# A change to a kernel

A Trainium2 kernel in raw Bass. Each change is traced through the code before it is run; then its result is given, and at the end why.

## The inputs

From the reference program:

~~~python
kernel_name = 'mk_recurrent_d1_jaxref_r8_6560c7'
~~~

The reference program's inputs, by name, type and shape:

~~~text
L0_attn_x: float32 [8, 512, 128]
L0_attn_Wq: float32 [8, 128, 128]
L0_attn_bq: float32 [8, 128]
L0_attn_Wk: float32 [8, 128, 128]
L0_attn_bk: float32 [8, 128]
L0_attn_Wv: float32 [8, 128, 128]
L0_attn_bv: float32 [8, 128]
L0_attn_Wo: float32 [8, 128, 128]
L0_attn_bo: float32 [8, 128]
L0_attn_g1: float32 [8, 128]
L0_attn_be1: float32 [8, 128]
L0_attn_g2: float32 [8, 128]
L0_attn_be2: float32 [8, 128]
L0_attn_W1: float32 [8, 128, 512]
L0_attn_c1: float32 [8, 512]
L0_attn_W2: float32 [8, 512, 128]
L0_attn_c2: float32 [8, 128]
L0_attn_gf: float32 [128]
L0_attn_bef: float32 [128]
L0_ffn_ln_g: float32 [128]
L0_ffn_ln_b: float32 [128]
L0_ffn_bn_g: float32 [128]
L0_ffn_bn_b: float32 [128]
L0_ffn_bn_mean: float32 [128]
L0_ffn_bn_var: float32 [128]
L0_ffn_Wr: float32 [128, 8]
L0_ffn_br: float32 [8]
L0_ffn_W_down: float32 [8, 128, 64]
L0_ffn_b_down: float32 [8, 64]
L0_ffn_W_up: float32 [8, 64, 128]
L0_ffn_b_up: float32 [8, 128]
~~~

## The kernel

This version passes the check below. Parts that the changes do not touch are left out, as marked.

~~~python
import concourse.bass as bass
from concourse import mybir
from contextlib import ExitStack
P = 128
EPS = 1e-5
DEN_EPS = 1e-6
def build(nc, x, Wq, bq, Wk, bk, Wv, bv, Wo, bo, g1, be1, g2, be2, W1, c1, W2, c2, gf, bef,
          ln_g, ln_b, bn_g, bn_b, bn_mean, bn_var, Wr, br, W_down, b_down, W_up, b_up, out):
    F32 = mybir.dt.float32
    F32R = mybir.dt.float32r
    I32 = mybir.dt.int32
    ALU = mybir.AluOpType
    ACT = mybir.ActivationFunctionType
    AX = mybir.AxisListType
    SEQS, S, D = x.shape
    L = Wq.shape[0]
    F = W1.shape[2]
    FC = F // P
# ... lines 19 to 25 left out
    with ExitStack() as ctx:
# ... lines 27 to 36 left out
        mean_mat = sb("mean_mat", [P, P], F32R)
        ones = sb("ones", [P, P])
        eps_col = sb("eps_col", [P, 1])
# ... lines 40 to 45 left out
        NVEC = 7 * L + FC * L + 6
        R_C1 = 7 * L
        R_FFN = R_C1 + FC * L
        cols = sb("cols", [P, NVEC])
        NLV = 7 + FC
# ... lines 51 to 54 left out
        z_hi = sb("z_hi", [P, SEQS, S], F32R)
# ... lines 56 to 58 left out
        raw_w2 = sb("raw_w2", [P, FC, D])
# ... lines 60 to 76 left out
        w2_sum = sb("w2_sum", [P, FC])
        w2_c = sb("w2_c", [P, FC, D])
        w2_hi = sb("w2_hi", [P, FC, D], F32R)
        w2_lo = sb("w2_lo", [P, FC, D], F32R)
# ... lines 81 to 86 left out
        c1_f = sb("c1_f", [P, FC])
        colb = sb("colb", [P, FC + 2])
        cb2 = sb("cb2", [P, 1])
# ... lines 90 to 103 left out
        sq1 = sb("sq1", [P, S])
        sq1_hi = sb("sq1_hi", [P, S], F32R)
        sq1_lo = sb("sq1_lo", [P, S], F32R)
        sq2 = sb("sq2", [P, S])
        sq2_hi = sb("sq2_hi", [P, S], F32R)
        sq2_lo = sb("sq2_lo", [P, S], F32R)
        lnv1 = sb("lnv1", [P, S])
        lnv2 = sb("lnv2", [P, S])
        rstd1 = sb("rstd1", [P, S])
        rstd2 = sb("rstd2", [P, S])
# ... lines 114 to 116 left out
        z2 = sb("z2", [P, S])
        hid = sb("hid", [P, FC, S])
        hid_hi = sb("hid_hi", [P, FC, S], F32R)
        hid_lo = sb("hid_lo", [P, FC, S], F32R)
# ... lines 121 to 126 left out
        up_ps = [ps(f"up_ps{i}", [P, S]) for i in range(2)]
        down_ps = ps("down_ps", [P, S])
        names = """pool_waited sp_waited x_in vec_in row_in fold_in const_ready
            kv_ps kvblk kvt_sb att_fold ffn_fold wqkv_split cg2_split wo_ready w1_split ffnw_split
            sq1hi_s sq1lo_s sq2hi_s sq2lo_s hid_hi_s hid_lo_s
# ... lines 132 to 136 left out
            den_ps den_sb rden_s qn att_done sq1_s var1 lnv1_s rstd1_s z1_s z1hi_s z1lo_s
            up gelu down sq2_s var2 lnv2_s rstd2_s z2_s z2hi_s state
# ... lines 139 to 151 left out
        ATT_STEPS, FFN_STEPS = 7, 7
        def dve_fold_att_first(dve, l, wait_free):
            a = l * ATT_STEPS
            dve.wait_ge(s["raw_loaded"], l * LOADS + LOADS)
            if wait_free:
                dve.wait_ge(s["attb_ps"], l)
                dve.wait_ge(s["attb_ready"], l * 5)
                dve.wait_ge(s["wqkv_split"], l * 2)
                dve.wait_ge(s["cg2_split"], l * 2)
            nc.vector.tensor_scalar(lv_a[:, :], layer_vecs[:, l, :], 1.0, None, ALU.mult).then_inc(s["att_fold"], 1)
            nc.vector.reduce_sum(wo_sum[:, :], raw_att[:, 3, :], AX.X).then_inc(s["att_fold"], 1)
            dve.wait_ge(s["att_fold"], a + 1)
            nc.vector.tensor_tensor(bo_be2[:, :], lv_a[:, V_BO:V_BO + 1], lv_a[:, V_BE2P:V_BE2P + 1],
                                    ALU.add).then_inc(s["att_fold"], 1)
            dve.wait_ge(s["att_fold"], a + 2)
            nc.vector.tensor_scalar(wo_sum[:, :], wo_sum[:, :], 1.0 / D, None,
                                    ALU.mult).then_inc(s["att_fold"], 1)
            nc.vector.tensor_scalar(be2_bc[:, :], ones[:, :], lv_a[:, V_BE2P:V_BE2P + 1], None,
                                    ALU.mult).then_inc(s["att_fold"], 1)
            nc.vector.tensor_scalar(fold_att[:, :], raw_att[:, 0:3, :], lv_a[:, V_G2P:V_G2P + 1], None,
                                    ALU.mult).then_inc(s["att_fold"], 1)
            nc.vector.tensor_scalar(fold_cg2[:, :], centre[:, :], lv_a[:, V_G2P:V_G2P + 1], None,
                                    ALU.mult).then_inc(s["att_fold"], 1)
        def dve_split_wqkv(dve, l, wait_free):
# ... lines 176 to 179 left out
            nc.vector.tensor_copy(wqkv_hi[:, :], fold_att[:, :]).then_inc(s["wqkv_split"], 1)
            dve.wait_ge(s["wqkv_split"], l * 2 + 1)
            nc.vector.tensor_tensor(wqkv_lo[:, :], fold_att[:, :], wqkv_hi[:, :].bitcast(F32),
                                    ALU.subtract).then_inc(s["wqkv_split"], 1)
        def dve_split_cg2(dve, l, wait_free):
            dve.wait_ge(s["att_fold"], l * ATT_STEPS + 7)
            if wait_free:
                dve.wait_ge(s["att_done"], l * SEQS)
            nc.vector.tensor_copy(cg2_hi[:, :], fold_cg2[:, :]).then_inc(s["cg2_split"], 1)
            dve.wait_ge(s["cg2_split"], l * 2 + 1)
            nc.vector.tensor_tensor(cg2_lo[:, :], fold_cg2[:, :], cg2_hi[:, :].bitcast(F32),
                                    ALU.subtract).then_inc(s["cg2_split"], 1)
        def dve_fold_wo(dve, l, wait_free):
# ... lines 193 to 195 left out
            nc.vector.tensor_scalar(wo_c[:, :], raw_att[:, 3, :], wo_sum[:, :], None,
                                    ALU.subtract).then_inc(s["wo_ready"], 1)
        def dve_fold_att_biases(dve, l, wait_free):
# ... lines 199 to 206 left out
            nc.vector.tensor_scalar(bkv1_bc[:, 0:D], BIAS[:, 0:D], 1.0, None, ALU.add).then_inc(s["attb_ready"], 1)
            nc.vector.tensor_copy(bkv1_bc[:, D:2 * D], BIAS[:, D:2 * D]).then_inc(s["attb_ready"], 1)
            nc.vector.tensor_copy(colb[:, :], COLB[:, 1:3 + FC]).then_inc(s["attb_ready"], 1)
            nc.vector.tensor_scalar(bq_f[:, 0:1], COLB[:, 0:1], lv_a[:, V_BQ:V_BQ + 1], None,
                                    ALU.add).then_inc(s["attb_ready"], 1)
            nc.vector.tensor_scalar(bq_f[:, 1:2], COLB[:, 0:1], lv_a[:, V_BQ:V_BQ + 1], 1.0,
                                    ALU.add, ALU.add).then_inc(s["attb_ready"], 1)
        def dve_fold_ffn_first(dve, l, wait_free):
            f = l * FFN_STEPS
# ... lines 216 to 220 left out
            nc.vector.tensor_scalar(lv_f[:, :], layer_vecs[:, l, :], 1.0, None, ALU.mult).then_inc(s["ffn_fold"], 1)
            nc.vector.reduce_sum(w2_sum[:, :], raw_w2[:, :, :], AX.X).then_inc(s["ffn_fold"], 1)
            dve.wait_ge(s["ffn_fold"], f + 1)
            nc.vector.tensor_tensor(c2_be1[:, :], lv_f[:, V_C2:V_C2 + 1], lv_f[:, V_BE1:V_BE1 + 1],
                                    ALU.add).then_inc(s["ffn_fold"], 1)
            dve.wait_ge(s["ffn_fold"], f + 2)
            nc.vector.tensor_scalar(w2_sum[:, :], w2_sum[:, :], 1.0 / D, None,
                                    ALU.mult).then_inc(s["ffn_fold"], 1)
            nc.vector.tensor_scalar(fold_w1[:, :], raw_w1[:, :], lv_f[:, V_G1:V_G1 + 1], None,
                                    ALU.mult).then_inc(s["ffn_fold"], 1)
            nc.vector.tensor_scalar(fold_cg1[:, :], centre[:, :], lv_f[:, V_G1:V_G1 + 1], None,
                                    ALU.mult).then_inc(s["ffn_fold"], 1)
            dve.wait_ge(s["ffn_fold"], f + 4)
            nc.vector.tensor_tensor(w2_c[:, :, :], raw_w2[:, :, :],
                                    w2_sum[:, :].unsqueeze(2).to_broadcast([P, FC, D]),
                                    ALU.subtract).then_inc(s["ffn_fold"], 1)
        def dve_split_w1(dve, l, wait_free):
            dve.wait_ge(s["ffn_fold"], l * FFN_STEPS + 5)
            if wait_free:
                dve.wait_ge(s["up"], l * SEQS * FC)
            nc.vector.tensor_copy(w1_hi[:, :], fold_w1[:, :]).then_inc(s["w1_split"], 1)
            dve.wait_ge(s["w1_split"], l * 2 + 1)
            nc.vector.tensor_tensor(w1_lo[:, :], fold_w1[:, :], w1_hi[:, :].bitcast(F32),
                                    ALU.subtract).then_inc(s["w1_split"], 1)
        def dve_split_ffn(dve, l, wait_free):
            dve.wait_ge(s["ffn_fold"], l * FFN_STEPS + 7)
# ... lines 247 to 251 left out
            nc.vector.tensor_tensor(cg1_lo[:, :], fold_cg1[:, :], cg1_hi[:, :].bitcast(F32),
                                    ALU.subtract).then_inc(s["ffnw_split"], 1)
            dve.wait_ge(s["ffnw_split"], l * 4 + 2)
            nc.vector.tensor_tensor(w2_lo[:, :, :], w2_c[:, :, :], w2_hi[:, :, :].bitcast(F32),
                                    ALU.subtract).then_inc(s["ffnw_split"], 1)
        def dve_fold_c1(dve, l, wait_free):
            dve.wait_ge(s["attb_ready"], l * 5 + 5)
            if wait_free:
                dve.wait_ge(s["gelu"], l * SEQS * FC)
            nc.vector.tensor_tensor(c1_f[:, :], colb[:, 1:1 + FC], lv_f[:, V_C1:V_C1 + FC],
                                    ALU.add).then_inc(s["c1_ready"], 1)
        def dve_fold_cb2(dve, l, wait_free):
            if wait_free:
                dve.wait_ge(s["sq2_s"], l * SEQS)
                dve.wait_ge(s["z2_s"], l * SEQS)
            nc.vector.tensor_copy(cb2[:, :], colb[:, 1 + FC:2 + FC]).then_inc(s["cb2_ready"], 1)
        def pe_fold_biases(pe, l, wait_free):
# ... lines 269 to 276 left out
            pe.wait_ge(s["ffn_fold"], l * FFN_STEPS + 3)
            for j in range(FC):
                nc.tensor.matmul(COLB[:, 2 + j:3 + j], raw_w1[:, j * P:(j + 1) * P], lv_f[:, V_BE1:V_BE1 + 1],
                                 start=True, stop=True)
            nc.tensor.matmul(COLB[:, 2 + FC:3 + FC], centre[:, :], c2_be1[:, :],
# ... lines 282 to 309 left out
        with nc.Block() as block:
            @block.sync
            def _(sp):
# ... lines 313 to 316 left out
                sp.dma_start(vec_rows[R_C1:R_C1 + FC * L, :],
# ... lines 318 to 336 left out
            def _(pool):
# ... lines 338 to 341 left out
                nc.gpsimd.memset(eps_col[:, :], EPS).then_inc(c, 1)
# ... lines 343 to 354 left out
                nc.gpsimd.tensor_tensor(centre[:, :], ident[:, :], mean_f32[:, :], ALU.subtract).then_inc(c, 1)
                nc.gpsimd.memset(kv1[:, :, 2 * D:2 * D + 1], 1.0).then_inc(c, 1)
                nc.gpsimd.tensor_copy(mean_mat[:, :], mean_f32[:, :]).then_inc(c, 1)
            @block.scalar
            def _(act):
                act.wait_ge(s["const_ready"], 13)
                act.wait_ge(s["stats"], SEQS * TT)
                nc.scalar.activation(std_x[:, :], mv[:, :, 1], ACT.Sqrt, bias=eps_col[:, :]).then_inc(s["rstd_x"], 1)
                act.wait_ge(s["stats"], SEQS * TT + 2)
                nc.scalar.activation(t_x[:, :], t_x[:, :], ACT.Sqrt, bias=eps_col[:, :]).then_inc(s["rstd_x"], 1)
                act.wait_ge(s["cols_ready"], 1)
                nc.scalar.activation(bn_v[:, 0:1], cols[:, R_FFN + 5:R_FFN + 6], ACT.Sqrt, bias=eps_col[:, :]).then_inc(s["rstd_x"], 1)
                for b in range(SEQS):
                    act.wait_ge(s["zin_ps"], b + 1)
                    nc.scalar.activation(z_hi[:, b, :], kv_ps[b % 2][:, :, :], ACT.Identity).then_inc(s["zin_hi"], 1)
                    act.wait_ge(s["zff_ps"], b + 1)
                    nc.scalar.activation(zf_fm[:, b, :], up_ps[b % 2][:, :], ACT.Identity,
                                         scale=cols[:, R_FFN:R_FFN + 1], bias=cols[:, R_FFN + 1:R_FFN + 2],
                                         accum_out=zf_sum[:, b:b + 1]).then_inc(s["zff"], 1)
                act.wait_ge(s["logit"], 3)
                nc.scalar.activation(lg_e[:, :], lg[:, :], ACT.Exp, bias=r_cols[:, 0:1],
                                     accum_out=r_cols[:, 1:2]).then_inc(s["softmax_e"], 1)
                act.wait_ge(s["gate_bc_r"], 1)
                for b in range(SEQS):
                    act.wait_ge(s["eh_ps"], b + 1)
                    act.wait_ge(e_in[b % 2], 64 * (b // 2 + 1))
                    nc.scalar.activation(e_hid[:, b % 2, :], q_ps[0:HID, :] if b % 2 else att_ps[0:HID, :], ACT.Relu,
                                         bias=eb_down[:, b % 2:b % 2 + 1]).then_inc(s["eh"], 1)
                    act.wait_ge(s["ey"], b + 1)
                    nc.scalar.activation(gate_tm[:, b, :, :], e_y[:, b % 2, :], ACT.Silu,
                                         scale=gate_bc[:, b:b + 1]).then_inc(s["gated"], 1)
            @block.tensor
            def _(pe):
# ... lines 388 to 390 left out
                for b in range(SEQS):
                    pe.wait_ge(s["xn"], 8 * b + 8)
                    if b >= 2:
                        pe.wait_ge(s["state"], b - 1)
# ... lines 395 to 400 left out
                    for t in range(TT):
                        last = nc.tensor.transpose(up_ps[b % 2][:, t * P:(t + 1) * P],
# ... lines 403 to 406 left out
                nc.tensor.matmul(down_ps[0:SEQS, 0:E], z_bn[:, :], wr_sb[:, :], start=True, stop=True).then_inc(s["logit_ps"], 1)
# ... lines 408 to 410 left out
                nc.tensor.matmul(down_ps[:, 0:SEQS], ones[0:SEQS, :], gate_d[:, :], start=True, stop=True).then_inc(s["gate_ps"], 1)
                pe.wait_ge(s["gate_bc_r"], 1)
                for b in range(SEQS):
# ... lines 414 to 419 left out
                    for t in range(TT):
                        last = nc.tensor.matmul(up_ps[b % 2][:, t * P:(t + 1) * P], e_hid[:, b % 2, t * P:(t + 1) * P],
# ... lines 422 to 424 left out
            def _(dve):
# ... lines 426 to 436 left out
                nc.vector.tensor_tensor(t_x[:, :], r_x[:, :], r_x[:, :], ALU.mult).then_inc(s["fstd"], 1)
                dve.wait_ge(s["fstd"], 1)
                nc.vector.tensor_tensor(t_x[:, :], t_x[:, :], mv[:, :, 1], ALU.mult).then_inc(s["stats"], 1)
# ... lines 440 to 442 left out
                nc.vector.tensor_tensor(r_f[:, :], t_x[:, :], r_x[:, :], ALU.mult).then_inc(s["fstd"], 1)
# ... lines 444 to 453 left out
                nc.vector.tensor_copy(layer_vecs[:, 0:L, V_C1:V_C1 + FC],
                                      cols[:, R_C1:R_C1 + FC * L].rearrange("p (l j) -> p l j", l=L)).then_inc(s["lv_ready"], 1)
# ... lines 456 to 465 left out
                for b in range(SEQS):
                    if b >= 2:
                        dve.wait_ge(s["zff_ps"], b - 1)
                    for t in range(TT):
                        i = b * TT + t
                        nc.vector.tensor_scalar(xn_tm[:, b % 2, t * D:(t + 1) * D], x_tm[:, b, t, :], mv[:, i, 0:1],
                                                r_x[:, i:i + 1], ALU.subtract, ALU.mult).then_inc(s["xn"], 1)
                        nc.vector.tensor_scalar(zf_tm[:, b % 2, t * D:(t + 1) * D], x_tm[:, b, t, :], mv[:, i, 0:1],
                                                r_f[:, i:i + 1], ALU.subtract, ALU.mult).then_inc(s["xn"], 1)
                    if b >= 1:
                        c = b - 1
                        dve.wait_ge(s["zin_hi"], c + 1)
                        nc.vector.tensor_tensor(z_lo[:, c, :], kv_ps[c % 2][:, :, :], z_hi[:, c, :].bitcast(F32),
                                                ALU.subtract).then_inc(s["state"], 1)
                c = SEQS - 1
                dve.wait_ge(s["zin_hi"], c + 1)
                nc.vector.tensor_tensor(z_lo[:, c, :], kv_ps[c % 2][:, :, :], z_hi[:, c, :].bitcast(F32),
                                        ALU.subtract).then_inc(s["state"], 1)
# ... lines 484 to 488 left out
                nc.vector.tensor_scalar(z_bn[:, :], zf_sum[:, :], 1.0 / S, None, ALU.mult).then_inc(ch, 1)
                dve.wait_ge(ch, 2)
                nc.vector.tensor_scalar(z_bn[:, :], z_bn[:, :], cols[:, R_FFN + 4:R_FFN + 5], bn_v[:, 1:2],
                                        ALU.subtract, ALU.mult).then_inc(ch, 1)
                dve.wait_ge(ch, 3)
                nc.vector.tensor_scalar(z_bn[:, :], z_bn[:, :], cols[:, R_FFN + 2:R_FFN + 3],
                                        cols[:, R_FFN + 3:R_FFN + 4], ALU.mult, ALU.add).then_inc(ch, 1)
                lgs = s["logit"]
                dve.wait_ge(s["logit_ps"], 1)
                nc.vector.tensor_tensor(lg[:, :], down_ps[0:SEQS, 0:E], br_bc[:, :], ALU.add).then_inc(lgs, 1)
                dve.wait_ge(lgs, 1)
                nc.vector.reduce_max(r_cols[:, 2:3], lg[:, :], AX.X).then_inc(lgs, 1)
                dve.wait_ge(lgs, 2)
                nc.vector.tensor_scalar(r_cols[:, 0:1], r_cols[:, 2:3], -1.0, None, ALU.mult).then_inc(lgs, 1)
                dve.wait_ge(s["softmax_e"], 1)
                nc.vector.reciprocal(r_cols[:, 3:4], r_cols[:, 1:2]).then_inc(lgs, 1)
                dve.wait_ge(lgs, 4)
                nc.vector.tensor_scalar(lg_e[:, :], lg_e[:, :], r_cols[:, 3:4], None, ALU.mult).then_inc(lgs, 1)
                dve.wait_ge(lgs, 5)
                pm = s["pmax_r"]
                nc.vector.reduce_max(r_cols[:, 4:5], lg_e[:, :], AX.X).then_inc(pm, 1)
                dve.wait_ge(pm, 1)
                nc.vector.tensor_scalar(gate_d[:, :], ident[0:SEQS, 0:SEQS], r_cols[:, 4:5], None, ALU.mult).then_inc(pm, 2)
                nc.vector.tensor_scalar(lg[:, :], lg_e[:, :], r_cols[:, 4:5], None, ALU.is_equal).then_inc(lgs, 1)
                dve.wait_ge(lgs, 6)
                nc.vector.tensor_tensor(lg[:, :], lg[:, :], expert_m8[:, :], ALU.mult).then_inc(lgs, 1)
                dve.wait_ge(lgs, 7)
                nc.vector.tensor_reduce(r_cols[:, 5:6], lg[:, :], AX.X, ALU.min).then_inc(lgs, 1)
                dve.wait_ge(lgs, 8)
                nc.vector.tensor_scalar(expert_i[:, :], r_cols[:, 5:6], float(E), None, ALU.add).then_inc(s["routed"], 1)
                dve_fold_att_biases(dve, 0, False)
                dve.wait_ge(s["attb_ready"], 5)
                nc.vector.tensor_copy(cb1[:, :], colb[:, 0:1]).then_inc(s["cb1_ready"], 1)
                dve_fold_c1(dve, 0, False)
                dve_fold_cb2(dve, 0, False)
                dve.wait_ge(s["gate_ps"], 1)
                nc.vector.tensor_copy(gate_bc[:, :], down_ps[:, 0:SEQS]).then_inc(s["gate_bc_r"], 1)
                for b in range(SEQS):
                    dve.wait_ge(s["ey_ps"], b + 1)
                    dve.wait_ge(e_in[b % 2], 64 * (b // 2 + 1))
                    if b >= 2:
                        dve.wait_ge(s["gated"], b - 1)
                    nc.vector.tensor_tensor(e_y[:, b % 2, :].rearrange("p (t d) -> p t d", d=D),
                                            up_ps[b % 2][:, :].rearrange("p (t d) -> p t d", d=D),
                                            eb_up[:, b % 2, :].unsqueeze(1).to_broadcast([P, TT, D]),
                                            ALU.add).then_inc(s["ey"], 1)
        def three_pass(dst, w_hi, w_lo, a_hi, a_lo, start, stop):
            nc.tensor.matmul(dst, w_hi, a_hi, start=start, stop=False)
            nc.tensor.matmul(dst, w_lo, a_hi, start=False, stop=False)
            return nc.tensor.matmul(dst, w_hi, a_lo, start=False, stop=stop)
        def is_unit(u):
            return not isinstance(u, int) or 0 <= u < UNITS
        def after_first(u):
            return not isinstance(u, int) or u > 0
        def is_layer(l):
            return not isinstance(l, int) or l < L
        def pe_kv(pe, u, b):
            pe.wait_ge(s["state"], u + 1)
            if after_first(u):
                pe.wait_ge(s["kv_biased"], u * 2)
            for t in range(TT):
                a_hi, a_lo = z_hi[:, b, t * P:(t + 1) * P], z_lo[:, b, t * P:(t + 1) * P]
                dst = kv_ps[t // 2][:, t % 2, :]
                nc.tensor.matmul(dst, a_hi, wqkv_hi[:, D:3 * D], start=True, stop=False)
                nc.tensor.matmul(dst, a_hi, wqkv_lo[:, D:3 * D], start=False, stop=False)
                last = nc.tensor.matmul(dst, a_lo, wqkv_hi[:, D:3 * D], start=False, stop=True)
                if t % 2:
                    last.then_inc(s["kvproj"], 1)
        def pe_q(pe, u, b):
            if after_first(u):
                pe.wait_ge(s["qphi"], u)
            three_pass(q_ps[:, :], wqkv_hi[:, 0:D], wqkv_lo[:, 0:D], z_hi[:, b, :], z_lo[:, b, :],
                       True, True).then_inc(s["qproj"], 1)
        def pe_kv_ksum(pe, u):
            pe.wait_ge(s["kphi"], u + 1)
            if after_first(u):
                pe.wait_ge(s["kvo_sb"], u)
            for t in range(TT):
                last = nc.tensor.matmul(KV_KSUM, k_phi[:, t, :], kv1[:, t, D:2 * D + 1], start=(t == 0), stop=(t == TT - 1))
            last.then_inc(s["kv_ps"], 1)
        def pe_kv_transpose(pe, u):
            pe.wait_ge(s["kvblk"], u + 1)
            nc.tensor.transpose(KVT, kv_blk[:, :], ident[:, :]).then_inc(s["kvt_ps"], 1)
        def pe_kvo_den(pe, u):
# ... lines 573 to 580 stand in the diff
                pe.wait_ge(s["z1_s"], u)
            three_pass(att_ps[:, :], cg2_hi[:, :], cg2_lo[:, :], z_hi[:, b, :], z_lo[:, b, :], True, False)
# ... lines 583 to 607 stand in the diff
                three_pass(up_ps[j % 2][:, :], w1_hi[:, j * P:(j + 1) * P], w1_lo[:, j * P:(j + 1) * P],
                           z1_hi[:, b % 2, :], z1_lo[:, b % 2, :], True, True).then_inc(s["up"], 1)
        def pe_down(pe, u, b):
            if after_first(u):
                pe.wait_ge(s["z2_s"], u)
            three_pass(down_ps[:, :], cg1_hi[:, :], cg1_lo[:, :], z1_hi[:, b % 2, :], z1_lo[:, b % 2, :], True, False)
            for j in range(FC):
                pe.wait_ge(s["hid_lo_s"], u * FC + j + 1)
                last = three_pass(down_ps[:, :], w2_hi[:, j, :], w2_lo[:, j, :], hid_hi[:, j, :], hid_lo[:, j, :],
                                  False, j == FC - 1)
            last.then_inc(s["down"], 1)
        def pe_period(pe, l, b):
            p = l * SEQS + b
            att, ffn, ln1, ln2, proj = is_unit(p), is_unit(p - 2), is_unit(p - 1), is_unit(p - 3), is_unit(p + 1)
            if ffn:
                if b == 2:
                    pe.wait_ge(s["w1_split"], l * 2 + 2)
                pe_up(pe, p - 2, b)
            if att:
                if b == SEQS - 1:
# ... lines 628 to 639 stand in the diff
                pe_kv(pe, p + 1, (b + 1) % SEQS)
            if att:
                if b == 0:
                    pe.wait_ge(s["wo_ready"], l + 1)
                pe_kvo_den(pe, p)
            if proj:
                pe_q(pe, p + 1, (b + 1) % SEQS)
            if ffn:
                if b == 2:
                    pe.wait_ge(s["ffnw_split"], l * 4 + 4)
                pe_down(pe, p - 2, b)
            if att:
                if b == 0:
                    pe.wait_ge(s["cg2_split"], l * 2 + 2)
                pe_att(pe, p, b)
            if b == SEQS - 2 and is_layer(l + 1):
                pe_fold_biases(pe, l + 1, True)
        def act_period(act, l, b):
            p = l * SEQS + b
            att, ffn, ln1, ln2, proj = is_unit(p), is_unit(p - 2), is_unit(p - 1), is_unit(p - 3), is_unit(p + 1)
            u, v = p - 2, p - 3
            if ffn:
                if b == 2:
                    act.wait_ge(s["c1_ready"], l + 1)
                for j in range(FC):
                    act.wait_ge(s["up"], u * FC + j + 1)
                    if after_first(u):
                        act.wait_ge(s["hid_lo_s"], (u - 1) * FC + j + 1)
# ... lines 668 to 689 stand in the diff
                act.wait_ge(s["den_sb"], p + 1)
                if after_first(p):
                    act.wait_ge(s["qn"], p)
                nc.scalar.activation(rden[:, :], den[:, :], ACT.Exp, scale=-1.0).then_inc(s["rden_s"], 1)
            if proj:
                act.wait_ge(s["kmin"], p + 2)
                if after_first(p + 1):
                    act.wait_ge(s["kphi"], p + 1)
                nc.scalar.activation(k_exp[:, :, :], k_min[:, :, :], ACT.Exp, bias=neg1_col[:, :]).then_inc(s["kexp"], 1)
                act.wait_ge(s["qmin"], p + 2)
                if after_first(p + 1):
                    act.wait_ge(s["qphi"], p + 1)
                nc.scalar.activation(q_exp[:, :], q_min[:, :], ACT.Exp).then_inc(s["qexp"], 1)
            nc.scalar.preload_act_table_set("gelu_and_others")
            if ffn:
                act.wait_ge(s["down"], u + 1)
                if b == 2:
                    act.wait_ge(s["cb2_ready"], l + 1)
                if after_first(u):
                    act.wait_ge(s["sq2lo_s"], u)
                nc.scalar.activation(sq2[:, :], down_ps[:, :], ACT.Square, bias=cb2[:, :]).then_inc(s["sq2_s"], 1)
            if att:
                act.wait_ge(s["att_done"], p + 1)
                if b == 0:
                    act.wait_ge(s["cb1_ready"], l + 1)
                if after_first(p):
                    act.wait_ge(s["sq1lo_s"], p)
                nc.scalar.activation(sq1[:, :], att_ps[:, :], ACT.Square, bias=cb1[:, :]).then_inc(s["sq1_s"], 1)
        def dve_kv_bias(dve, u):
            if after_first(u):
                dve.wait_ge(s["kv_ps"], u)
            for i in range(2):
                dve.wait_ge(s["kvproj"], u * 2 + i + 1)
# ... lines 723 to 728 stand in the diff
            nc.vector.tensor_scalar(k_min[:, :, :], kv1[:, :, 0:D], 1.0, None, ALU.min).then_inc(s["kmin"], 1)
        def dve_q_min(dve, u):
            dve.wait_ge(s["qproj"], u + 1)
# ... lines 732 to 742 stand in the diff
            if after_first(u):
                dve.wait_ge(s["qn"], u)
            nc.vector.scalar_tensor_tensor(q_phi[:, :], q_ps[:, :], bq_f[:, 1:2], q_exp[:, :],
                                           ALU.add, ALU.max).then_inc(s["qphi"], 1)
        def dve_blocks(dve, u):
            dve.wait_ge(s["kv_ps"], u + 1)
            if after_first(u):
                dve.wait_ge(s["den_ps"], u)
            nc.vector.tensor_scalar(ksum_blk[:, :], head_mask[:, :], KV_KSUM[:, D:D + 1], None, ALU.mult).then_inc(s["ksumblk"], 1)
            nc.vector.tensor_tensor(kv_blk[:, :], KV_KSUM[:, 0:D], head_mask[:, :], ALU.mult).then_inc(s["kvblk"], 1)
        def dve_kvt(dve, u):
            dve.wait_ge(s["kvt_ps"], u + 1)
            if after_first(u):
                dve.wait_ge(s["kvo_ps"], u)
            nc.vector.tensor_copy(kvT_blk[:, :], KVT).then_inc(s["kvt_sb"], 1)
        def dve_kvo(dve, u):
            dve.wait_ge(s["kvo_ps"], u + 1)
            if after_first(u):
                dve.wait_ge(s["att_done"], u)
            nc.vector.tensor_copy(kvo[:, :], KVO).then_inc(s["kvo_sb"], 1)
        def dve_period(dve, l, b):
            p = l * SEQS + b
            att, ffn, ln1, ln2, proj = is_unit(p), is_unit(p - 2), is_unit(p - 1), is_unit(p - 3), is_unit(p + 1)
            u, v = p - 2, p - 3
            fold = is_layer(l + 1)
            folded = not isinstance(l, int) or 0 < l < L
            if ln1:
                dve.wait_ge(s["sq1_s"], p)
# ... lines 771 to 776 stand in the diff
                dve_split_ffn(dve, l, True)
            if ffn:
                if after_first(u):
                    dve.wait_ge(s["down"], u)
                for j in range(FC):
                    dve.wait_ge(s["gelu"], u * FC + j + 1)
                    nc.vector.tensor_copy(hid_hi[:, j, :], hid[:, j, :]).then_inc(s["hid_hi_s"], 1)
            if att:
                dve_blocks(dve, p)
# ... lines 786 to 822 stand in the diff
            if b == SEQS - 3 and fold:
                dve_fold_att_first(dve, l + 1, True)
                dve_fold_ffn_first(dve, l + 1, True)
            if b == SEQS - 2 and fold:
                dve_split_wqkv(dve, l + 1, True)
            if b == SEQS - 1 and fold and att:
                dve_fold_wo(dve, l + 1, True)
            if ffn:
                dve.wait_ge(s["sq2_s"], u + 1)
                if after_first(u):
                    dve.wait_ge(s["var2"], u)
                nc.vector.tensor_copy(sq2_hi[:, :], sq2[:, :]).then_inc(s["sq2hi_s"], 1)
            if b == SEQS - 2 and fold:
                dve_fold_att_biases(dve, l + 1, True)
        def pool_period(pool, l, b):
# ... lines 838 to 849 stand in the diff
                for j in range(FC):
                    pool.wait_ge(s["hid_hi_s"], u * FC + j + 1)
                    nc.gpsimd.tensor_tensor(hid_lo[:, j, :], hid[:, j, :], hid_hi[:, j, :].bitcast(F32),
                                            ALU.subtract).then_inc(s["hid_lo_s"], 1)
            if ln1:
                pool.wait_ge(s["z1hi_s"], p)
                nc.gpsimd.tensor_tensor(z1_lo[:, (b - 1) % 2, :], z1[:, :], z1_hi[:, (b - 1) % 2, :].bitcast(F32),
                                        ALU.subtract).then_inc(s["z1lo_s"], 1)
            if ln2:
                pool.wait_ge(s["z2hi_s"], v + 1)
                nc.gpsimd.tensor_tensor(z_lo[:, (b - 3) % SEQS, :], z2[:, :], z_hi[:, (b - 3) % SEQS, :].bitcast(F32),
                                        ALU.subtract).then_inc(s["state"], 1)
            if ffn:
                pool.wait_ge(s["sq2hi_s"], u + 1)
                if after_first(u):
                    pool.wait_ge(s["var2"], u)
                nc.gpsimd.tensor_tensor(sq2_lo[:, :], sq2[:, :], sq2_hi[:, :].bitcast(F32),
                                        ALU.subtract).then_inc(s["sq2lo_s"], 1)
        with nc.Block() as block:
            def all_periods(eng, period):
                period(eng, -1, SEQS - 1)
                for b in range(SEQS):
                    period(eng, 0, b)
                with eng.Fori(1, L - 1) as l:
                    for b in range(SEQS):
                        period(eng, l, b)
                for b in range(SEQS + 3):
                    period(eng, L - 1 + b // SEQS, b % SEQS)
            @block.sync
            def _(sp):
                with sp.Fori(1, L) as l:
                    sp.wait_ge(s["wo_ready"], l)
                    sp.wait_ge(s["wqkv_split"], l * 2)
                    sp.sem_inc(s["sp_waited"], 1)
                    sp.wait_ge(s["ffn_fold"], l * FFN_STEPS)
                    sp.wait_ge(s["attb_ps"], l)
                    sp.sem_inc(s["sp_waited"], 1)
                    sp.wait_ge(s["ffnb_ps"], l)
                    sp.sem_inc(s["sp_waited"], 1)
                    load_layer(sp, l)
            @block.gpsimd
            def _(pool):
                all_periods(pool, pool_period)
            @block.tensor
            def _(pe):
                all_periods(pe, pe_period)
            @block.scalar
            def _(act):
                all_periods(act, act_period)
            @block.vector
            def _(dve):
                all_periods(dve, dve_period)
        h_tm = hid[:, :, :].rearrange("p b (t d) -> p b t d", d=D)
        y_tm = sb("y_tm", [P, 2, TT, D])
        f_st = sb("f_st", [P, SEQS * TT, 6])
        f_mv = sb("f_mv", [P, SEQS * TT, 2])
        f_std = sb("f_std", [P, SEQS * TT])
        f_r = sb("f_r", [P, SEQS * TT])
        g_hi, g_lo = cg2_hi, cg2_lo
        o_sent = [sem(f"o_sent{i}") for i in range(2)]
        with nc.Block() as block:
            @block.gpsimd
            def _(pool):
                f = s["fin"]
                nc.gpsimd.tensor_scalar(fold_cg2[:, :], ident[:, :], layer_vecs[:, L, V_G2P:V_G2P + 1], None,
                                        ALU.mult).then_inc(f, 1)
                nc.gpsimd.tensor_scalar(be2_bc[:, :], ones[:, :], layer_vecs[:, L, V_BE2P:V_BE2P + 1], None,
                                        ALU.mult).then_inc(f, 1)
                pool.wait_ge(f, 2)
                nc.gpsimd.tensor_copy(g_hi[:, :], fold_cg2[:, :]).then_inc(f, 1)
                pool.wait_ge(f, 3)
                nc.gpsimd.tensor_tensor(g_lo[:, :], fold_cg2[:, :], g_hi[:, :].bitcast(F32), ALU.subtract).then_inc(f, 1)
            @block.tensor
            def _(pe):
                pe.wait_ge(s["fin"], 4)
                nc.tensor.matmul(small_ps[:, 0:P], be2_bc[:, :], ident[:, :], start=True, stop=True).then_inc(s["bias_in"], 1)
                banks = [up_ps[0], up_ps[1]]
                for b in range(SEQS):
                    if b >= 2:
                        pe.wait_ge(s["htm"], b - 1)
                    for t in range(TT):
                        a_hi, a_lo = z_hi[:, b, t * P:(t + 1) * P], z_lo[:, b, t * P:(t + 1) * P]
                        dst = banks[b % 2][:, t * P:(t + 1) * P]
                        nc.tensor.matmul(dst, a_hi, g_hi[:, :], start=True, stop=False)
                        nc.tensor.matmul(dst, a_hi, g_lo[:, :], start=False, stop=False)
                        last = nc.tensor.matmul(dst, a_lo, g_hi[:, :], start=False, stop=True)
                    last.then_inc(s["htm_ps"], 1)
            @block.scalar
            def _(act):
                for b in range(SEQS):
                    act.wait_ge(s["fstd"], 3 + TT * (b + 1))
                    nc.scalar.activation(f_std[:, b * TT:(b + 1) * TT], f_mv[:, b * TT:(b + 1) * TT, 1], ACT.Sqrt,
                                         bias=eps_col[:, :]).then_inc(s["frstd"], 1)
            @block.vector
            def _(dve):
                dve.wait_ge(s["bias_in"], 1)
                nc.vector.tensor_copy(bkv1_bc[:, 0:P], small_ps[:, 0:P]).then_inc(s["zsum"], 1)
                dve.wait_ge(s["zsum"], 1)
                sc = s["eh"]
                sent = 0
                for b in range(SEQS + 1):
                    if b < SEQS:
                        dve.wait_ge(s["htm_ps"], b + 1)
                        nc.vector.tensor_tensor(h_tm[:, b % 4], up_ps[b % 2][:, :].rearrange("p (t d) -> p t d", d=D),
                                                bkv1_bc[:, 0:P].unsqueeze(1).to_broadcast([P, TT, D]),
                                                ALU.add).then_inc(s["htm"], 1)
                        dve.wait_ge(s["htm"], b + 1)
                        for t in range(TT):
                            nc.vector.bn_stats(f_st[:, b * TT + t, :], h_tm[:, b % 4, t, :]).then_inc(s["fstat"], 1)
                        for t in range(TT):
                            dve.wait_ge(s["fstat"], SEQS * TT + b * TT + t + 1)
                            nc.vector.bn_aggr(f_mv[:, b * TT + t, :], f_st[:, b * TT + t, :]).then_inc(s["fstd"], 1)
                    if b >= 1:
# ... lines 963 to 970 left out
                        for t in range(TT):
                            i = c * TT + t
                            nc.vector.tensor_scalar(y[:, t, :], h_tm[:, c % 4, t, :], f_mv[:, i, 0:1], f_r[:, i:i + 1],
                                                    ALU.subtract, ALU.mult).then_inc(s["z1hi_s"], 1)
                        dve.wait_ge(s["z1hi_s"], UNITS + TT * (c + 1))
                        nc.vector.tensor_tensor(y, y, gf_bc[:, :].unsqueeze(1).to_broadcast([P, TT, D]), ALU.mult).then_inc(s["z2hi_s"], 1)
                        dve.wait_ge(s["z2hi_s"], UNITS + 3 * c + 1)
                        nc.vector.tensor_tensor(y, y, bef_bc[:, :].unsqueeze(1).to_broadcast([P, TT, D]), ALU.add).then_inc(s["z2hi_s"], 1)
                        dve.wait_ge(s["z2hi_s"], UNITS + 3 * c + 2)
                        nc.vector.tensor_tensor(y, y, gate_tm[:, c], ALU.mult).then_inc(s["z2hi_s"], 1)
                        dve.wait_ge(s["z2hi_s"], UNITS + 3 * c + 3)
                        nc.vector.tensor_tensor(y, y, x_tm[:, c], ALU.add).then_inc(s["out_sent"], 1)
# ... lines 983 to 1007 left out
~~~

## The check

Each version is built for the chip and then run in the instruction-level simulator with its race detector on. The run must end, and the outputs must be finite and agree with the reference within bounds. A version can fail by a data race, a semaphore race, a deadlock, NaN or inf, wrong values, a read of memory that it has not written, or a refusal by the build. The simulator fills memory that was never written with NaN and refuses most reads of bytes that still belong to an earlier tile.

## Change 1, to the kernel above

~~~diff
--- before.py
+++ after.py
@@ -573,8 +573,8 @@
             pe.wait_ge(s["kvt_sb"], u + 1)
             nc.tensor.matmul(KVO, kvT_blk[:, :], wo_c[:, :], start=True, stop=True).then_inc(s["kvo_ps"], 1)
             pe.wait_ge(s["qphi"], u + 1)
-            if is_unit(u - 3):
-                pe.wait_ge(s["lnv2_s"], u - 2)
+            if is_unit(u - 1):
+                pe.wait_ge(s["lnv1_s"], u)
             nc.tensor.matmul(up_ps[1][:, :], ksum_blk[:, :], q_phi[:, :], start=True, stop=True).then_inc(s["den_ps"], 1)
         def pe_att(pe, u, b):
             if after_first(u):
@@ -583,25 +583,24 @@
             pe.wait_ge(s["kvo_sb"], u + 1)
             pe.wait_ge(s["qn"], u + 1)
             nc.tensor.matmul(att_ps[:, :], kvo[:, :], q_n[:, :], start=False, stop=True).then_inc(s["att_done"], 1)
+        def pe_var2(pe, u):
+            if is_unit(u + 1):
+                pe.wait_ge(s["gelu"], (u + 2) * FC - 1)
+            pe.wait_ge(s["sq2lo_s"], u + 1)
+            nc.tensor.matmul(up_ps[0][:, :], mean_mat[:, :], sq2_hi[:, :], start=True, stop=False)
+            nc.tensor.matmul(up_ps[0][:, :], mean_mat[:, :], sq2_lo[:, :], start=False, stop=True).then_inc(s["var2"], 1)
         def pe_var1(pe, u):
             if is_unit(u - 1):
-                pe.wait_ge(s["gelu"], u * FC - 1)
-            pe.wait_ge(s["sq1hi_s"], u + 1)
-            nc.tensor.matmul(up_ps[0][:, :], mean_mat[:, :], sq1_hi[:, :], start=True, stop=False)
+                pe.wait_ge(s["gelu"], u * FC)
             pe.wait_ge(s["sq1lo_s"], u + 1)
-            nc.tensor.matmul(up_ps[0][:, :], mean_mat[:, :], sq1_lo[:, :], start=False, stop=True).then_inc(s["var1"], 1)
-        def pe_var2(pe, u):
-            if is_unit(u + 1):
-                pe.wait_ge(s["gelu"], (u + 2) * FC)
-            pe.wait_ge(s["sq2hi_s"], u + 1)
-            nc.tensor.matmul(up_ps[1][:, :], mean_mat[:, :], sq2_hi[:, :], start=True, stop=False)
-            pe.wait_ge(s["sq2lo_s"], u + 1)
-            nc.tensor.matmul(up_ps[1][:, :], mean_mat[:, :], sq2_lo[:, :], start=False, stop=True).then_inc(s["var2"], 1)
+            nc.tensor.matmul(up_ps[1][:, :], mean_mat[:, :], sq1_hi[:, :], start=True, stop=False)
+            nc.tensor.matmul(up_ps[1][:, :], mean_mat[:, :], sq1_lo[:, :], start=False, stop=True).then_inc(s["var1"], 1)
         def pe_up(pe, u, b):
             pe.wait_ge(s["z1lo_s"], u + 1)
             if is_unit(u + 1):
                 pe.wait_ge(s["den_sb"], u + 2)
-            pe.wait_ge(s["lnv1_s"], u + 1)
+            if after_first(u):
+                pe.wait_ge(s["lnv2_s"], u)
             for j in range(FC):
                 if j >= 2:
                     pe.wait_ge(s["gelu"], u * FC + j - 1)
@@ -628,12 +627,12 @@
                     if is_layer(l + 1):
                         pe.wait_ge(s["attb_ready"], l * 5 + 10)
                 pe_kv_ksum(pe, p)
+            if ln2:
+                pe_var2(pe, p - 3)
+            if att:
+                pe_kv_transpose(pe, p)
             if ln1:
                 pe_var1(pe, p - 1)
-            if att:
-                pe_kv_transpose(pe, p)
-            if ln2:
-                pe_var2(pe, p - 3)
             if proj:
                 if b == SEQS - 1:
                     pe.wait_ge(s["wqkv_split"], l * 2 + 4)
@@ -668,22 +667,22 @@
                     nc.scalar.activation(hid[:, j, :], up_ps[j % 2][:, :], ACT.Gelu,
                                          bias=c1_f[:, j:j + 1]).then_inc(s["gelu"], 1)
             nc.scalar.preload_act_table_set("natural_log_exp_and_others")
+            if ln2:
+                act.wait_ge(s["var2"], v + 1)
+                nc.scalar.activation(lnv2[:, :], up_ps[0][:, :], ACT.Ln, bias=eps_col[:, :]).then_inc(s["lnv2_s"], 1)
             if ln1:
                 act.wait_ge(s["var1"], p)
-                nc.scalar.activation(lnv1[:, :], up_ps[0][:, :], ACT.Ln, bias=eps_col[:, :]).then_inc(s["lnv1_s"], 1)
+                nc.scalar.activation(lnv1[:, :], up_ps[1][:, :], ACT.Ln, bias=eps_col[:, :]).then_inc(s["lnv1_s"], 1)
             if ln2:
-                act.wait_ge(s["var2"], v + 1)
-                nc.scalar.activation(lnv2[:, :], up_ps[1][:, :], ACT.Ln, bias=eps_col[:, :]).then_inc(s["lnv2_s"], 1)
+                act.wait_ge(s["lnv2_s"], v + 1)
+                if after_first(v):
+                    act.wait_ge(s["z2_s"], v)
+                nc.scalar.activation(rstd2[:, :], lnv2[:, :], ACT.Exp, scale=-0.5).then_inc(s["rstd2_s"], 1)
             if ln1:
                 act.wait_ge(s["lnv1_s"], p)
                 if after_first(p - 1):
                     act.wait_ge(s["z1_s"], p - 1)
                 nc.scalar.activation(rstd1[:, :], lnv1[:, :], ACT.Exp, scale=-0.5).then_inc(s["rstd1_s"], 1)
-            if ln2:
-                act.wait_ge(s["lnv2_s"], v + 1)
-                if after_first(v):
-                    act.wait_ge(s["z2_s"], v)
-                nc.scalar.activation(rstd2[:, :], lnv2[:, :], ACT.Exp, scale=-0.5).then_inc(s["rstd2_s"], 1)
             if att:
                 act.wait_ge(s["den_ps"], p + 1)
                 nc.scalar.activation(den[:, :], up_ps[1][:, :], ACT.Ln, bias=den_eps_col[:, :]).then_inc(s["den_sb"], 1)
@@ -723,6 +722,7 @@
                 nc.vector.tensor_tensor(kv1[:, 2 * i:2 * i + 2, 0:2 * D], kv_ps[i][:, :, :],
                                         bkv1_bc[:, :].unsqueeze(1).to_broadcast([P, 2, 2 * D]),
                                         ALU.add).then_inc(s["kv_biased"], 1)
+        def dve_k_min(dve, u):
             if after_first(u):
                 dve.wait_ge(s["kexp"], u)
             dve.wait_ge(s["kv_biased"], u * 2 + 2)
@@ -732,11 +732,14 @@
             if after_first(u):
                 dve.wait_ge(s["qexp"], u)
             nc.vector.tensor_scalar(q_min[:, :], q_ps[:, :], bq_f[:, 0:1], 0.0, ALU.add, ALU.min).then_inc(s["qmin"], 1)
-        def dve_phi(dve, u):
+        def dve_k_phi(dve, u, between=None):
             dve.wait_ge(s["kexp"], u + 1)
             nc.vector.tensor_scalar(k_exp[:, :, :], k_exp[:, :, :], -1.0, 1.0, ALU.add, ALU.add).then_inc(s["kexpm1"], 1)
+            if between:
+                between()
             dve.wait_ge(s["kexpm1"], u + 1)
             nc.vector.tensor_tensor(k_phi[:, :, :], k_exp[:, :, :], kv1[:, :, 0:D], ALU.max).then_inc(s["kphi"], 1)
+        def dve_q_phi(dve, u):
             dve.wait_ge(s["qexp"], u + 1)
             nc.vector.tensor_scalar(q_exp[:, :], q_exp[:, :], -1.0, 1.0, ALU.add, ALU.add).then_inc(s["qexpm1"], 1)
             dve.wait_ge(s["qexpm1"], u + 1)
@@ -771,6 +774,9 @@
                 if after_first(p - 1):
                     dve.wait_ge(s["var1"], p - 1)
                 nc.vector.tensor_copy(sq1_hi[:, :], sq1[:, :]).then_inc(s["sq1hi_s"], 1)
+                dve.wait_ge(s["sq1hi_s"], p)
+                nc.vector.tensor_tensor(sq1_lo[:, :], sq1[:, :], sq1_hi[:, :].bitcast(F32),
+                                        ALU.subtract).then_inc(s["sq1lo_s"], 1)
             if b == 0 and folded:
                 dve_split_cg2(dve, l, True)
             if b == 2 and folded:
@@ -786,37 +792,44 @@
                 dve_kvt(dve, p)
             if proj:
                 dve_kv_bias(dve, p + 1)
+            if ln2:
+                dve.wait_ge(s["rstd2_s"], v + 1)
+                if after_first(v):
+                    dve.wait_ge(s["state"], v + SEQS)
+                nc.vector.scalar_tensor_tensor(z2[:, :], down_ps[:, :], cb2[:, :], rstd2[:, :],
+                                               ALU.add, ALU.mult).then_inc(s["z2_s"], 1)
+            if proj:
+                dve_k_min(dve, p + 1)
             if ln1:
                 dve.wait_ge(s["rstd1_s"], p)
                 if after_first(p - 1):
                     dve.wait_ge(s["z1lo_s"], p - 1)
                 nc.vector.scalar_tensor_tensor(z1[:, :], att_ps[:, :], cb1[:, :], rstd1[:, :],
                                                ALU.add, ALU.mult).then_inc(s["z1_s"], 1)
+            if ln2:
+                dve.wait_ge(s["z2_s"], v + 1)
+                nc.vector.tensor_copy(z_hi[:, (b - 3) % SEQS, :], z2[:, :]).then_inc(s["z2hi_s"], 1)
+            if proj:
+                dve_q_min(dve, p + 1)
+            if ln1:
                 dve.wait_ge(s["z1_s"], p)
                 if is_unit(p - 3):
                     dve.wait_ge(s["down"], p - 2)
                 nc.vector.tensor_copy(z1_hi[:, (b - 1) % 2, :], z1[:, :]).then_inc(s["z1hi_s"], 1)
             if att and b == 0 and folded:
                 nc.vector.tensor_copy(cb1[:, :], colb[:, 0:1]).then_inc(s["cb1_ready"], 1)
-            if att:
-                dve_kvo(dve, p)
-            if ln2:
-                dve.wait_ge(s["rstd2_s"], v + 1)
-                if after_first(v):
-                    dve.wait_ge(s["state"], v + SEQS)
-                nc.vector.scalar_tensor_tensor(z2[:, :], down_ps[:, :], cb2[:, :], rstd2[:, :],
-                                               ALU.add, ALU.mult).then_inc(s["z2_s"], 1)
-                dve.wait_ge(s["z2_s"], v + 1)
-                nc.vector.tensor_copy(z_hi[:, (b - 3) % SEQS, :], z2[:, :]).then_inc(s["z2hi_s"], 1)
             if b == 2 and folded:
                 dve_fold_cb2(dve, l, True)
-            if proj:
-                dve_q_min(dve, p + 1)
             if att:
                 dve.wait_ge(s["rden_s"], p + 1)
+                if after_first(p):
+                    dve.wait_ge(s["att_done"], p)
                 nc.vector.tensor_tensor(q_n[:, :], q_phi[:, :], rden[:, :], ALU.mult).then_inc(s["qn"], 1)
             if proj:
-                dve_phi(dve, p + 1)
+                dve_k_phi(dve, p + 1, (lambda: dve_kvo(dve, p)) if att else None)
+                dve_q_phi(dve, p + 1)
+            elif att:
+                dve_kvo(dve, p)
             if b == 1 and folded:
                 dve_fold_c1(dve, l, True)
                 dve_split_w1(dve, l, True)
@@ -838,12 +851,6 @@
             p = l * SEQS + b
             ffn, ln1, ln2 = is_unit(p - 2), is_unit(p - 1), is_unit(p - 3)
             u, v = p - 2, p - 3
-            if ln1:
-                pool.wait_ge(s["sq1hi_s"], p)
-                if after_first(p - 1):
-                    pool.wait_ge(s["var1"], p - 1)
-                nc.gpsimd.tensor_tensor(sq1_lo[:, :], sq1[:, :], sq1_hi[:, :].bitcast(F32),
-                                        ALU.subtract).then_inc(s["sq1lo_s"], 1)
             if ffn:
                 if after_first(u):
                     pool.wait_ge(s["down"], u)
~~~

### Trace

1. The diff, hunk by hunk.
 - `pe_kvo_den`: guard before the `up_ps[1]` denominator matmul changes from `lnv2_s >= u-2` to `lnv1_s >= u`.
 - `pe_var2`: now writes `up_ps[0]`; waits on `gelu` `(u+2)*FC-1` and on `sq2lo_s`.
 - `pe_var1`: now writes `up_ps[1]`; waits on `gelu` `u*FC` and on `sq1lo_s`. Both drop the separate `..hi_s` wait.
 - `pe_up`: the `lnv1_s >= u+1` wait is replaced by `lnv2_s >= u` for u > 0.
 - `pe_period`: order becomes up, ksum, var2, KV transpose, var1, kv, kvo/den, q, down, att.
 - `act_period`: Ln of `up_ps[0]` into `lnv2` first, then Ln of `up_ps[1]` into `lnv1`; the Exp pair is swapped likewise.
 - DVE: `dve_kv_bias` split into bias and `dve_k_min`; `dve_phi` split into `dve_k_phi` and `dve_q_phi`, with `dve_kvo` inside `dve_k_phi`; `sq1_lo` is formed on DVE; z1 and z2 steps are interleaved; `q_n` gains an `att_done` wait.
 - Pool: the `sq1_lo` block with its waits on `sq1hi_s` and `var1` is removed.

2. `sq1_lo` on DVE. `sq1_hi` is preceded by `dve.wait_ge(s["sq1_s"], p)` and, after the first unit, `var1 >= p-1`. Those same waits stand before the new subtract on the same queue. The read of `sq1_hi` follows `dve.wait_ge(s["sq1hi_s"], p)`. The previous `sq1_lo` was read by the second var1 matmul, which raises `var1`, so the overwrite is ordered. ACT rewrites `sq1` only after `sq1lo_s >= p`, and that subtract waited for the hi copy. The operands are SBUF, with an F32R output and a `bitcast(F32)` input, as in the other DVE splits. PE waits only on `sq1lo_s`, whose producer waited for `sq1hi_s`, so both parts are complete. This closes.

3. Bank use in the first trips, by period p. At p = 0 the denominator goes to `up_ps[1]`; ACT reads it into `den`. At p = 1, `pe_var1(0)` writes `up_ps[1]`; `is_unit(-1)` is false, so only `sq1lo_s >= 1` guards it. That count descends from `sq1_s`, which follows `att_done >= 1`, which needs `qn`, then `rden_s`, then `den_sb >= 1`. The denominator read is therefore finished. `pe_kvo_den(1)` then waits `lnv1_s >= 1`, the read of var1(0). Closed.

4. p = 2: `pe_up(0)` waits `z1lo_s >= 1` and `den_sb >= 2`; `after_first(0)` is false, so no `lnv2_s` wait. The j = 1 write to `up_ps[1]` comes after the denominator of unit 1 was read. `pe_var1(1)` waits `gelu >= FC`, every gelu of unit 0. `ln2` is `is_unit(-1)`, false, so no var2 yet. `pe_kvo_den(2)` waits `lnv1_s >= 2`, given by ACT in this same period after var1(1). PE issues var1(1) before it. Closed.

5. p = 3, the first period with all stages, provided it is reached with `is_unit(0)` true for `p - 3`. PE begins with `pe_up(pe, p - 2, b)`, so u = 1. Its waits are `z1lo_s >= 2`, `den_sb >= 3` and, as 1 > 0, the new `pe.wait_ge(s["lnv2_s"], 1)`. Question: who raises `lnv2_s` to 1, and when?
 The printed increment is `nc.scalar.activation(lnv2[:, :], up_ps[0][:, :], ACT.Ln, ...).then_inc(s["lnv2_s"], 1)`, under `if ln2`, with v = p - 3. Unit 0 therefore has it in period 3, behind `act.wait_ge(s["var2"], v + 1)`, that is `var2 >= 1`.
 `var2` reaches 1 only from the second matmul of `pe_var2(pe, 0)`, which `pe_period` calls under `if ln2` in period 3, after `pe_up` and after `pe_kv_ksum`.

6. Could the wait be meant for the unit before, so that the count is already there? In general form: u = p - 2, and `lnv2_s >= p - 2` asks for units 0 to p - 3. Period p - 1 has processed LN2 of unit p - 4 only, so the count at the start of period p is p - 3, one short of the demand. At p = 3 it is 0 against 1. The removed wait was on `lnv1_s >= u + 1 = p - 1`, which asks for unit p - 2; LN1 of unit p - 2 runs in period p - 1, so that one was met in advance. The two LN stages are offset by two units, and the new number does not allow for it: the previous period can supply only `u - 1`.

7. Can PE pass the wait by some other path? PE is one instruction stream, and `pe.wait_ge` stands before the up matmuls in it. The Trainium skill's tensor engine page lets only LDWEIGHTS be pulled ahead, with matmuls kept in program order, so var2(0) cannot run first. On ACT, the gelu of unit 1 also waits: `act.wait_ge(s["up"], u * FC + j + 1)` for u = 1 needs a matmul from the blocked `pe_up`. ACT never reaches its `lnv2` line, and that line itself would wait for `var2`. The cycle holds doubly: PE on `lnv2_s`, ACT on `up`, and later on `var2`, both behind PE. No printed line outside raises `lnv2_s`; the left-out preamble is not seen, but an increment there to cover this is not shown anywhere.

8. Is p = 3 inside the static part? `all_periods` runs `period(eng, 0, b)` for b in `range(SEQS)`; the code uses `SEQS - 3`, `b == 2` and `(b - 3) % SEQS`. With SEQS of 4 or more, p = 3 is layer 0, b = 3; with a smaller SEQS it would merely fall in a later layer. Nothing skips the wait: `after_first(1)` is true for an int and true for a loop value.

9. The other new pieces, briefly. `pe_var2(u)` waits for `(u+2)*FC-1` gelus; with u = p - 3 this is all but the last gelu of unit p - 2. With even FC the last gelu reads `up_ps[1]`, so `up_ps[0]` is free. The `h_tm` index `b % 4` over `hid`'s FC axis is consistent with FC = 4.
 `dve_kvo` inside `dve_k_phi` waits `kvo_ps >= p+1`, which PE issues before `pe_q(p+1)`; `dve_q_min` has already needed `qproj` of p+1. The added `att_done >= p` before `q_n` concerns unit p - 1 and is met in the previous period. `dve_k_min` keeps its `kexp` and `kv_biased` waits. `z_hi` still waits on its own `z2_s`, and `z1_hi` on `z1_s`. None of these closes a further cycle or opens an unordered pair.

10. Weighing. Periods 0 to 2 run with ordered accesses. In period 3 the tensor engine waits for a count that only its own later matmul can lead to, on every schedule. No race or wrong value was found ahead of it. The run is forecast to stop there as a deadlock, with PE at the new `lnv2_s` wait in `pe_up`.

Verdict before the run: it deadlocks (chance of passing: 3 in 100).

### Result

The version deadlocked.

~~~text
DeadlockException: Deadlock detected!
simulate(): machine quiescent with 39 timeline(s) still parked — deadlock:
  core 0 I-1614: parked on SemWait { wait: SyncWait { sync_type: semaphore, id: 188, ant_name: Some("lnv2_s"), wait_mode: sem_ge_imm, wait_value: Some(1), wait_reg: None }, receive_overhead_ns: 29 }
  core 0 I-3714: parked on SemWait { wait: SyncWait { sync_type: semaphore, id: 183, ant_name: Some("up"), wait_mode: sem_ge_imm, wait_value: Some(5), wait_reg: None }, receive_overhead_ns: 4 }
  core 0 I-4902: parked on SemWait { wait: SyncWait { sync_type: semaphore, id: 184, ant_name: Some("gelu"), wait_mode: sem_ge_imm, wait_value: Some(5), wait_reg: None }, receive_overhead_ns: 7 }
~~~

## Trying a fix

Steps 5 to 7 found it: I-1614 is `pe_up` for u = 1 parked on `lnv2_s` 1, and the waits on `up` 5 and `gelu` 5 follow. By step 6's count the guard may demand only u - 1, the last LN2 read already issued.

~~~diff
--- before.py
+++ after.py
@@ -600,6 +600,6 @@
             if is_unit(u + 1):
                 pe.wait_ge(s["den_sb"], u + 2)
-            if after_first(u):
-                pe.wait_ge(s["lnv2_s"], u)
+            if is_unit(u - 2):
+                pe.wait_ge(s["lnv2_s"], u - 1)
             for j in range(FC):
                 if j >= 2:
~~~

In period p the last `up_ps[0]` variance is that of unit p - 4, so `lnv2_s` at u - 1 covers its read and is reached in the previous period. For `up_ps[1]`, `den_sb` and `z1lo_s` imply that the denominator and `lnv1` reads are over. The risk is a fault in the reordered DVE or tail periods that the deadlock hid; recounting their waits found no cycle or unordered pair. Chance of passing: 90 in 100.

The patched version passed the check.

The run confirms that the deadlock is gone and that no second fault showed behind it in this check; the patched version was not run on a chip. The patch cures the fault: `lnv2_s >= u - 1` still holds `pe_up` behind the last `lnv2` read of `up_ps[0]`. It keeps all of the change's reordering, and no other printed place needs mending. The reordered hunks passed together, and none was tested alone.

## Why change 1 failed

The rule comes from the code: a wait must not ask for a count that only a later instruction of the same queue can lead to. Before the change `up_ps[0]` held the var1 result, and `lnv1_s >= u + 1` was met in the period before `pe_up`.

A chip would hang too: the hang page of the Trainium skill lists an unsatisfiable set of semaphore waits as a cause.

The trace in hindsight. Steps 5 to 7 decided it, and they hold. Step 9's inference of FC = 4 agrees with the parked wait on `up`, and its argument for `kvo_ps` from `qproj` of p+1 holds, since `pe_kvo_den(p)` precedes `pe_q(p+1)` on the tensor queue.

The step 7 doubt about left-out lines is settled: no unseen increment of `lnv2_s` came to the rescue. The step 8 doubt about SEQS did not matter to the outcome. The patched version's pass agrees with step 9's finding of no further cycle or unordered pair in the reordered pieces.

To carry over. When a wait in a software-pipelined loop is moved to another stage's semaphore, write the demanded count in terms of the period and compare it with what the previous period has produced, given the order of the stages on the waiting engine's own queue.
